# A change to a kernel

A Trainium2 kernel in raw Bass. Each change is traced through the code before it is run; then its result is given, and at the end why.

## The inputs

From the reference program:

~~~python
kernel_name = 'mk_xattn_ffn_d1_seqx_r4_75c39f'
~~~

The reference program's inputs, by name, type and shape:

~~~text
x: float32 [8, 256, 512]
ctx_2048: float32 [8, 256, 512]
L0_xattn_theta_w: float32 [128, 256]
L0_xattn_theta_b: float32 [128]
L0_xattn_phi_w: float32 [128, 256]
L0_xattn_phi_b: float32 [128]
L0_xattn_g_w: float32 [128, 256]
L0_xattn_g_b: float32 [128]
L0_xattn_ln_gamma: float32 [128, 512]
L0_xattn_ln_beta: float32 [128, 512]
L0_xattn_out_w: float32 [256, 128]
L0_xattn_out_b: float32 [256]
L0_ffn_gate_w: float32 [32, 512]
L0_ffn_w_gate: float32 [32, 512, 192]
L0_ffn_w_up: float32 [32, 512, 192]
L0_ffn_w_down: float32 [32, 192, 512]
~~~

## The kernel

This version passes the check below. Parts that the changes do not touch are left out, as marked.

~~~python
from contextlib import ExitStack
import concourse.bass as bass
from concourse import mybir
F32 = mybir.dt.float32
ALU = mybir.AluOpType
ACT = mybir.ActivationFunctionType
AX_X = mybir.AxisListType.X
P = 128
EPS = 1e-5
TOPK = 8
LOWEST = -3.0e38
F32R = mybir.dt.float32r
BF16 = mybir.dt.bfloat16
I32 = mybir.dt.int32
def build(nc, x, ctx2, theta_w, theta_b, phi_w, phi_b, g_w, g_b, gamma, beta, out_w, out_b,
          gate_w, w_gate, w_up, w_down, out):
    NB, D, T = x.shape
    L = theta_w.shape[0]
    E, H, I = w_gate.shape
    U = D // P
    NG = NB * U
    TC = T // P
    HC = H // P
    I2 = I - P
    assert L == P and H == T
    TOK = NB * D
    REGION = TOK + P
    NT = TOK * TOPK // P + E
    SPARE = E * REGION
    WCOLS = HC * 2 * I + 2 * H
    GU_END, DA_END = HC * 2 * I, HC * 2 * I + H
# ... lines 32 to 34 left out
    with ExitStack() as es:
        def sb(name, shape, dt=F32):
            return es.enter_context(nc.sbuf_tensor(name, shape, dt))
        def sem(name):
            return es.enter_context(nc.semaphore(name))
        bank = [es.enter_context(nc.psum_tensor(f"bank{i}", [P, 512], F32)) for i in range(8)]
        THETA, PHI, GPROJ, ATT = 4, 5, 6, 7
# ... lines 42 to 73 left out
        xg = prob[:, 0:2, :]
        y_sb = prob[:, 2:4, :]
# ... lines 76 to 98 left out
        ones_b = sb("ones_b", [P, P], BF16)
        rowbase_i = sb("rowbase_i", [P, E], I32)
        rowbase = sb("rowbase", [P, E])
        lane_i = sb("lane_i", [P, 1], I32)
        lane = sb("lane", [P, 1])
        tile_no_i = sb("tile_no_i", [E, NT], I32)
        tile_no = sb("tile_no", [E, NT])
        neg_half = sb("neg_half", [P, U])
# ... lines 107 to 120 left out
        wsum = sb("wsum", [P, U])
        wrec = sb("wrec", [P, U])
        zero_rows = sb("zero_rows", [P, H])
        pad_slot = sb("pad_slot", [P, E], I32)
        pad_now = [sb(f"pad_now{i}", [P, 1], I32) for i in range(2)]
        n_col = sb("n_col", [E, 1])
        n_cmp = sb("n_cmp", [E, TOK // P])
        n_tile0 = sb("n_tile0", [E, 1])
        n_tile = sb("n_tile", [E, 1], BF16)
        cum_col = sb("cum_col", [E, 1])
        cum_row = sb("cum_row", [1, E], I32)
# ... lines 132 to 136 left out
        x_row = sb("x_row", [1, NT], I32)
        expert_of = sb("expert_of", [1, NT], I32)
        half_of = sb("half_of", [1, NT], I32)
        w_raw = sb("w_raw", [P, 2, WCOLS])
        w_hi = sb("w_hi", [P, 2, WCOLS], F32R)
        w_lo = sb("w_lo", [P, 2, WCOLS], F32R)
# ... lines 143 to 147 left out
        x_sorted = nc.dram_tensor("x_sorted", [SPARE + P, H], F32, kind="Internal").ap()
        y_sorted = nc.dram_tensor("y_sorted", [NT * P, H], F32, kind="Internal").ap()
# ... lines 150 to 159 left out
        var1_ready varh_ready var2_ready consts_i consts_f
        count_done n_col_ready n_cmp_ready n_tile0_ready n_tile_ready cum_done cum_ready past_ready owner_done
        owner_ready row_f_ready tables_ready
        pad_copied pad_zeroed hi_split expert_ready gu_done xT_done xT_hi_ready xT_lo_ready sil_ready act_ready
        actT_done aT_hi_ready aT_lo_ready aB_hi_ready y_done y_evac
        dve_passed pool_passed sp_passed combined out_stored before_done delta_ready y_key_ready y_key8_ready y_slots_ready""".split()
        S = {n: sem(n) for n in names}
        raw_loaded = [sem("raw_loaded0"), sem("raw_loaded1")]
        xg_loaded = [sem("xg_loaded0"), sem("xg_loaded1")]
        y_stored = [sem("y_stored0"), sem("y_stored1")]
        y_got_loaded = [sem("y_got_loaded0"), sem("y_got_loaded1")]
        block = es.enter_context(nc.Block())
        def wait(eng, name, value):
            if type(value) is not int or value > 0:
                eng.wait_ge(S[name], value)
        def wait_apart(eng, passed, *waits):
            for on, value in waits:
                if type(value) is not int or value > 0:
                    eng.wait_ge(on, value)
                    eng.sem_inc(S[passed], 1)
        def run_steps(eng, step):
            step(-1, False, False, True)
            step(0, False, True, True)
            step(1, True, True, True)
            with eng.Fori(2, NB - 1) as b:
                step(b, True, True, True)
            step(NB - 1, True, True, False)
            step(NB, True, False, False)
        def run_tiles(eng, step):
            step(0, 0, False, True, False)
            step(1, 1, True, True, False)
            step(2, 0, True, True, False)
            with eng.Fori(1, NT // 2 - 1) as pair:
                step(2 * pair + 1, 1, True, True, True)
                step(2 * pair + 2, 0, True, True, True)
            step(NT - 1, 1, True, False, True)
            step(NT, 0, True, False, True)
        def half(j, odd):
            return j // 2 if type(j) is int else (j - odd) // 2
        @block.sync
        def _(sp):
            def load_batch(b):
                sp.dma_start(x_all[:, bass.ds(U * b, U), :], x_v[:, bass.ds(U * b, U), :]).then_inc(S["batch_loaded"], 16)
                sp.dma_start(ctx_all[:, bass.ds(U * b, U), :], ctx_v[:, bass.ds(U * b, U), :]).then_inc(S["batch_loaded"], 16)
            load_batch(0)
            with sp.Fori(1, NB) as b:
                sp.wait_ge(S["batch_loaded"], 32 * b)
                load_batch(b)
            sp.wait_ge(S["tables_ready"], 2)
            sp.wait_ge(S["scattered"], 16 * U * TOPK * NB)
            sp.wait_ge(S["spare_zeroed"], 16)
            def load_tile(j, s, first):
                e = sp.value_load(expert_of[0:1, bass.ds(j, 1)], min_val=0, max_val=E - 1)
                row = sp.value_load(x_row[0:1, bass.ds(j, 1)], min_val=0, max_val=SPARE)
                wait_apart(sp, "sp_passed", (S["expert_ready"], e + 1), (S["xT_done"], 0 if first else j - 1))
                sp.dma_start(xg[:, s, :], x_sorted[bass.ds(row, P), :]).then_inc(xg_loaded[s], 16)
            def store_tile(j, s):
                wait_apart(sp, "sp_passed", (S["y_evac"], j + 1))
                sp.dma_start(y_sorted[bass.ds(P * j, P), :], y_sb[:, s, :]).then_inc(y_stored[s], 16)
            load_tile(0, 0, True)
            load_tile(1, 1, True)
            with sp.Fori(1, NT // 2) as pair:
                for s in range(2):
                    load_tile(2 * pair + s, s, False)
                    store_tile(2 * pair + s - 2, s)
            for s in range(2):
                store_tile(NT - 2 + s, s)
            for g in range(NG):
                sp.wait_ge(S["combined"], TOPK * (g + 1))
                sp.dma_start(out_v[:, g, :], x_all[:, g, :]).then_inc(S["out_stored"], 16)
            sp.wait_ge(S["out_stored"], 16 * NG)
        @block.gpsimd
        def _(pool):
            pool.memset(ident[:], 0.0).then_inc(S["const_zero"], 1)
            pool.memset(mean_mat[:], 1.0 / P).then_inc(S["const_ready"], 1)
            pool.memset(eps[:], EPS).then_inc(S["const_ready"], 1)
            pool.wait_ge(S["const_zero"], 1)
            pool.affine_select(out=ident[:], in_=ident[:], compare_op=ALU.not_equal, fill=1.0, base=0,
                               pattern=[[-1, P]], channel_multiplier=1).then_inc(S["const_ready"], 1)
            pool.memset(ones_b[:], 1.0).then_inc(S["const_ready"], 1)
            pool.memset(neg_half[:], -0.5).then_inc(S["const_ready"], 1)
            pool.memset(mask_sum[:], 0.0).then_inc(S["const_ready"], 1)
            pool.memset(zero_rows[:], 0.0).then_inc(S["const_ready"], 1)
            pool.iota(rowbase_i[:], [[REGION, E]], base=0, channel_multiplier=0).then_inc(S["consts_i"], 1)
            pool.iota(lane_i[:], [[0, 1]], base=0, channel_multiplier=1).then_inc(S["consts_i"], 1)
            pool.iota(tile_no_i[:], [[1, NT]], base=0, channel_multiplier=0).then_inc(S["consts_i"], 1)
            pool.wait_ge(S["const_ready"], 7)
            pool.wait_ge(S["consts_i"], 3)
            pool.affine_select(out=tri[:], in_=ones_b[:], compare_op=ALU.is_gt, fill=0.0, base=0,
                               pattern=[[1, P]], channel_multiplier=-1).then_inc(S["consts_f"], 1)
            pool.affine_select(out=tri_incl[:], in_=ones_b[0:E, 0:E], compare_op=ALU.is_ge, fill=0.0, base=0,
                               pattern=[[1, E]], channel_multiplier=-1).then_inc(S["consts_f"], 1)
            pool.tensor_copy(rowbase[:], rowbase_i[:]).then_inc(S["consts_f"], 1)
            pool.tensor_copy(lane[:], lane_i[:]).then_inc(S["consts_f"], 1)
            pool.tensor_copy(tile_no[:], tile_no_i[:]).then_inc(S["consts_f"], 1)
            pool.dma_start(x_sorted[SPARE:SPARE + P, :], zero_rows[:]).then_inc(S["spare_zeroed"], 16)
            def load_raw(e, s):
                gate_up = w_raw[:, s, 0:GU_END].rearrange("p (c i) -> p c i", c=HC)
                pool.dma_start(gate_up[:, :, 0:I], w_gate[bass.ds(e, 1), :, :].rearrange("a (c p) i -> p (a c) i", p=P)).then_inc(raw_loaded[s], 16)
                pool.dma_start(gate_up[:, :, I:2 * I], w_up[bass.ds(e, 1), :, :].rearrange("a (c p) i -> p (a c) i", p=P)).then_inc(raw_loaded[s], 16)
                pool.dma_start(w_raw[:, s, GU_END:DA_END], w_down[bass.ds(e, 1), 0:P, :].rearrange("a p h -> (a p) h")).then_inc(raw_loaded[s], 16)
                for at in (0, I2):
                    pool.dma_start(w_raw[at:at + I2, s, DA_END:WCOLS], w_down[bass.ds(e, 1), P:I, :].rearrange("a p h -> (a p) h")).then_inc(raw_loaded[s], 16)
            load_raw(0, 0)
            load_raw(1, 1)
            def pow_rstd(var, out_, ready, n, done):
                pool.wait_ge(S[ready], n)
                pool.tensor_tensor(out_, var, neg_half[:, 0:var.shape[1]], ALU.pow).then_inc(S[done], 1)
            def add_ctx(b):
                pool.wait_ge(S["xn1_ready"], b + 1)
                pool.wait_ge(S["batch_loaded"], 32 * b + 32)
                xs = x_all[:, bass.ds(U * b, U), :]
                pool.tensor_tensor(xs, xs, ctx_all[:, bass.ds(U * b, U), :], ALU.add).then_inc(S["xc_ready"], 1)
            def scatter(b, u):
                wait_apart(pool, "pool_passed", (S["slots_ready"], b + 1))
                for k in range(TOPK):
                    pool.indirect_dma_start(out=x_sorted, out_offset=bass.IndirectOffsetOnAxis(ap=slots[:, u, k:k + 1], axis=0),
                                            in_=xn2[:, u, :], in_offset=None).then_inc(S["scattered"], 16)
            def step(b, prev, cur, nxt, old=True):
                if nxt:
                    pow_rstd(var1[:], rstd1[:], "var1_ready", b + 2, "rstd1_ready")
                if prev and old:
                    scatter(b - 2, 0)
                if prev:
                    pow_rstd(varh[:], rstdh[:], "varh_ready", b, "rstdh_ready")
                if prev and old:
                    scatter(b - 2, 1)
                if cur:
                    add_ctx(b)
                if prev:
                    pow_rstd(var2[:], rstd2[:], "var2_ready", b, "rstd2_ready")
            step(-1, False, False, True)
            step(0, False, True, True)
            step(1, True, True, True, old=False)
            with pool.Fori(2, NB - 1) as b:
                step(b, True, True, True)
            step(NB - 1, True, True, False)
            step(NB, True, False, False)
            for u in range(U):
                scatter(NB - 1, u)
            def zero_padding(e, s):
                wait_apart(pool, "pool_passed", (S["pad_zeroed"], 16 * e - 16))
                pool.tensor_copy(pad_now[s][:], pad_slot[:, bass.ds(e, 1)]).then_inc(S["pad_copied"], 1)
                wait_apart(pool, "pool_passed", (S["pad_copied"], e + 1))
                pool.indirect_dma_start(out=x_sorted, out_offset=bass.IndirectOffsetOnAxis(ap=pad_now[s][:], axis=0),
                                        in_=zero_rows[:], in_offset=None).then_inc(S["pad_zeroed"], 16)
            def split(e, s, pair, reuse, more):
                free = pool.value_load(cum_row[0:1, bass.ds(e - 2, 1)], min_val=1, max_val=NT) if reuse else 0
                wait_apart(pool, "pool_passed", (raw_loaded[s], 80 * pair + 80), (S["y_done"], free))
                pool.tensor_copy(w_hi[:, s, :], w_raw[:, s, :]).then_inc(S["hi_split"], 1)
                pool.wait_ge(S["hi_split"], e + 1)
                pool.wait_ge(S["pad_zeroed"], 16 * e + 16)
                pool.tensor_tensor(w_lo[:, s, :], w_raw[:, s, :], w_hi[:, s, :].bitcast(F32), ALU.subtract).then_inc(S["expert_ready"], 1)
                if more:
                    pool.wait_ge(S["expert_ready"], e + 1)
                    load_raw(e + 2, s)
            pool.wait_ge(S["tables_ready"], 2)
            for s in range(2):
                zero_padding(s, s)
                split(s, s, 0, False, True)
            with pool.Fori(1, E // 2 - 1) as pair:
                for s in range(2):
                    zero_padding(2 * pair + s, s)
                    split(2 * pair + s, s, pair, True, True)
            for s in range(2):
                zero_padding(E - 2 + s, s)
                split(E - 2 + s, s, E // 2 - 1, True, False)
            pool.wait_ge(y_stored[0], 16 * (NT // 2))
            pool.wait_ge(y_stored[1], 16 * (NT // 2))
            pool.wait_ge(S["y_slots_ready"], 1)
            for g in range(NG):
                if g >= 2:
                    pool.wait_ge(S["combined"], TOPK * (g - 1))
                for k in range(TOPK):
                    pool.indirect_dma_start(out=y_got[:, g % 2, k, :], out_offset=None, in_=y_sorted,
                                            in_offset=bass.IndirectOffsetOnAxis(ap=slots_all[:, g, k:k + 1], axis=0)).then_inc(y_got_loaded[g % 2], 16)
        @block.scalar
        def _(act_e):
# ... lines 338 to 343 left out
            act_e.dma_start(ph_b[:], phi_b.rearrange("(l a) -> l a", a=1)).then_inc(S["vec_loaded"], 16)
            act_e.dma_start(gb_row[:], g_b.rearrange("(a l) -> a l", a=1).to_broadcast([P, L])).then_inc(S["vec_loaded"], 16)
            with nc.allow_non_contiguous_dma(reason="256 biases, once"):
                act_e.dma_start(o_b[:], out_b.rearrange("(u p) -> p u", p=P)).then_inc(S["vec_loaded"], 16)
# ... lines 348 to 351 left out
            def step(b, prev, cur, nxt):
                if cur:
                    if prev:
                        act_e.wait_ge(S["pt_done"], TC * b)
                    for t in range(TC):
                        act_e.wait_ge(S["rowmax_ready"], TC * b + t + 1)
                        act_e.activation(prob[:, t, :], bank[t][:], ACT.Exp, bias=nmax[:, t:t + 1],
                                         accum_out=esum[:, t:t + 1]).then_inc(S["exp_ready"], 1)
                if prev:
                    act_e.wait_ge(S["hB_ready"], b)
                    wait(act_e, "outp_done", U * b - U)
                    act_e.activation(hR[:], hB[:], ACT.Relu).then_inc(S["h_ready"], 1)
                if nxt:
                    if cur:
                        act_e.wait_ge(S["scores_done"], TC * b + TC)
                    act_e.wait_ge(S["theta_done"], b + 2)
                    act_e.activation(thX[:], bank[THETA][:], ACT.Identity, bias=th_b[:]).then_inc(S["theta_ready"], 1)
                    act_e.wait_ge(S["phi_done"], b + 2)
                    act_e.activation(phX[:], bank[PHI][:], ACT.Identity, bias=ph_b[:]).then_inc(S["phi_ready"], 1)
                if cur:
                    if prev:
                        act_e.wait_ge(S["pv_done"], b)
                    for s in (0, 2):
                        act_e.wait_ge(S["pt_done"], TC * b + s + 1)
                        act_e.activation(probT[:, s, :], bank[s % 2][:], ACT.Copy).then_inc(S["pt_act"], 1)
                if prev:
                    for u in range(U):
                        act_e.wait_ge(S["xnT_done"], U * b - U + u + 1)
                        wait(act_e, "logits_done", U * b - U)
                        act_e.activation(xnTb[:, u, :, :], bank[2 + u][:].rearrange("p (c t) -> p c t", c=HC), ACT.Copy).then_inc(S["xnT_ready"], 1)
                    act_e.wait_ge(S["zl_ready"], b)
                    wait(act_e, "hit_w_ready", b - 1)
                    act_e.activation(ez[:], zl[:], ACT.Exp).then_inc(S["ez_ready"], 1)
            run_steps(act_e, step)
            def xT_hi_part(j, s, first):
                act_e.wait_ge(S["xT_done"], j + 1)
                if not first:
                    act_e.wait_ge(S["gu_done"], j - 1)
                act_e.activation(xT_hi[:, s, :], bank[s][:], ACT.Copy).then_inc(S["xT_hi_ready"], 1)
            def ffn(j, s, prev, nxt, old):
                o = 1 - s
                if prev:
                    act_e.wait_ge(S["actT_done"], j)
                    if old:
                        act_e.wait_ge(S["y_done"], j - 2)
                    act_e.activation(aA_hi[:, o, :], bank[4 + o][:, 0:P], ACT.Copy).then_inc(S["aT_hi_ready"], 1)
                    act_e.activation(aB[0:I2, o, :], bank[4 + o][0:I2, P:2 * P], ACT.Copy).then_inc(S["aB_hi_ready"], 1)
                if not (type(j) is int and j == NT):
                    act_e.wait_ge(S["gu_done"], j + 1)
                    if old:
                        act_e.wait_ge(S["act_ready"], j - 1)
                    act_e.activation(sil[:, s, :], bank[2 + s][:, 0:I], ACT.Silu).then_inc(S["sil_ready"], 1)
                if nxt:
                    xT_hi_part(j + 1, o, not prev)
                if prev:
                    act_e.wait_ge(S["y_done"], j)
                    if old:
                        act_e.wait_ge(y_stored[o], 16 * half(j - 1, o))
                    act_e.activation(y_sb[:, o, :], bank[6 + o][:], ACT.Copy).then_inc(S["y_evac"], 1)
            xT_hi_part(0, 0, True)
            run_tiles(act_e, ffn)
        @block.vector
        def _(dve):
            for k in range(3):
                dve.wait_ge(S["wT_done"], k + 1)
                dve.tensor_copy(projT[:, k, :, :], bank[k][:, 0:U * L].rearrange("p (u l) -> p u l", u=U)).then_inc(S["wT_ready"], 1)
            dve.wait_ge(S["wT_done"], 5)
            dve.tensor_copy(outT[:], bank[3][:, 0:D]).then_inc(S["wT_ready"], 1)
            dve.tensor_copy(gateT[:], bank[4][:, 0:HC * E].rearrange("p (c e) -> p c e", c=HC)).then_inc(S["wT_ready"], 1)
            dve.wait_ge(S["vec_loaded"], 16 * 6)
            dve.wait_ge(S["consts_f"], 5)
            def step(b, prev, cur, nxt):
                if nxt:
                    wait_apart(dve, "dve_passed", (S["batch_loaded"], 32 * b + 64))
                    for u in range(U):
                        dve.bn_stats(bn1[:, u, :], x_all[:, bass.ds(U * b + U + u, 1), :].rearrange("p a t -> p (a t)")).then_inc(S["bn1_done"], 1)
                    wait_apart(dve, "dve_passed", (S["bn1_done"], U * b + 2 * U))
                    for u in range(U):
                        m = dve.bn_aggr(mv1[:, u, :], bn1[:, u, :])
                    m.then_inc(S["mv1_ready"], 1)
                    dve.wait_ge(S["mv1_ready"], b + 2)
                    dve.tensor_scalar(var1[:], mv1[:, :, 1], EPS, None, ALU.add).then_inc(S["var1_ready"], 1)
                if cur:
                    for t in range(TC):
# ... lines 436 to 484 left out
                if prev:
# ... lines 486 to 530 left out
                    dve.tensor_tensor(wk_all[:, bass.ds(U * b - U, U), :], wk[:],
                                      wrec[:].rearrange("p (u a) -> p u a", a=1).to_broadcast([P, U, TOPK]), ALU.mult).then_inc(S["w_ready"], 1)
                if cur:
                    dve.wait_ge(S["pv_done"], b + 1)
                    dve.bn_stats(bnO[:], bank[ATT][:]).then_inc(S["bnO_done"], 1)
                    wait_apart(dve, "dve_passed", (S["bnO_done"], b + 1))
                    dve.bn_aggr(mvO[:], bnO[:]).then_inc(S["bnO_ready"], 1)
                if nxt:
                    dve.wait_ge(S["g_done"], b + 2)
                    dve.tensor_tensor(gX[:], bank[GPROJ][:].rearrange("p (s l) -> p s l", s=TC),
                                      gb_row[:].rearrange("p (a l) -> p a l", a=1).to_broadcast([P, TC, L]), ALU.add).then_inc(S["gx_ready"], 1)
                if cur:
                    dve.wait_ge(S["mm1_done"], b + 1)
                    dve.wait_ge(S["bnO_ready"], b + 1)
                    dve.tensor_copy(mu[:], bank[PHI][:, 0:1]).then_inc(S["mu_ready"], 1)
                    dve.wait_ge(S["mu_ready"], b + 1)
                    dve.tensor_tensor(dmu[:], mvO[:, 0:1], mu[:], ALU.subtract).then_inc(S["dmu_ready"], 1)
                    dve.wait_ge(S["dmu_ready"], b + 1)
                    dve.scalar_tensor_tensor(vO[:], dmu[:], dmu[:], mvO[:, 1:2], ALU.mult, ALU.add).then_inc(S["v_ready"], 1)
            run_steps(dve, step)
            dve.wait_ge(S["w_ready"], NB)
            dve.wait_ge(S["count_done"], 2)
            dve.scalar_tensor_tensor(pad_slot[:], bank[0][:, 0:E], lane[:], rowbase[:], ALU.add, ALU.add).then_inc(S["tables_ready"], 1)
            dve.tensor_copy(n_col[:], bank[1][0:E, 0:1]).then_inc(S["n_col_ready"], 1)
            dve.wait_ge(S["n_col_ready"], 1)
            dve.tensor_scalar(n_cmp[:], tile_no[:, 0:TOK // P], float(P), n_col[:], ALU.mult, ALU.is_lt).then_inc(S["n_cmp_ready"], 1)
            dve.wait_ge(S["n_cmp_ready"], 1)
            dve.tensor_reduce(n_tile0[:], n_cmp[:], AX_X, ALU.add).then_inc(S["n_tile0_ready"], 1)
            dve.wait_ge(S["n_tile0_ready"], 1)
            dve.tensor_scalar(n_tile[:], n_tile0[:], 1.0, None, ALU.max).then_inc(S["n_tile_ready"], 1)
            dve.tensor_scalar(n_tile_b[:], ones_b[0:E, :], n_tile0[:], 1.0, ALU.mult, ALU.max).then_inc(S["n_tile_ready"], 1)
            dve.wait_ge(S["cum_done"], 1)
            dve.tensor_copy(cum_col[:], bank[2][0:E, 0:1]).then_inc(S["cum_ready"], 1)
            dve.tensor_copy(cum_row[:], bank[3][0:1, 0:E]).then_inc(S["cum_ready"], 1)
            dve.wait_ge(S["cum_ready"], 2)
            dve.tensor_scalar(past[:], tile_no[:], cum_col[:], None, ALU.is_ge).then_inc(S["past_ready"], 1)
            dve.wait_ge(S["owner_done"], 1)
            dve.tensor_copy(owner[:], bank[4][0:1, 0:NT]).then_inc(S["owner_ready"], 1)
            dve.tensor_scalar(owner_row[:], bank[4][0:1, 0:NT], float(REGION), None, ALU.mult).then_inc(S["owner_ready"], 1)
            dve.tensor_tensor(tile_in[:], tile_no[0:1, :], bank[5][0:1, 0:NT], ALU.subtract).then_inc(S["owner_ready"], 1)
            dve.wait_ge(S["owner_ready"], 3)
            dve.tensor_scalar(expert_of[:], owner[:], float(E - 1), None, ALU.min).then_inc(S["owner_ready"], 1)
            dve.scalar_tensor_tensor(row_f[:], tile_in[:], float(P), owner_row[:], ALU.mult, ALU.add).then_inc(S["row_f_ready"], 1)
            dve.wait_ge(S["owner_ready"], 4)
            dve.tensor_scalar(half_of[:], expert_of[:], 1, None, ALU.bitwise_and)
            dve.wait_ge(S["row_f_ready"], 1)
            dve.tensor_scalar(x_row[:], row_f[:], float(SPARE), None, ALU.min).then_inc(S["tables_ready"], 1)
            def xT_lo_part(j, s, first):
                dve.wait_ge(S["xT_hi_ready"], j + 1)
                if not first:
                    dve.wait_ge(S["gu_done"], j - 1)
                dve.tensor_tensor(xT_lo[:, s, :], bank[s][:], xT_hi[:, s, :].bitcast(F32), ALU.subtract).then_inc(S["xT_lo_ready"], 1)
            def ffn(j, s, prev, nxt, old):
                o = 1 - s
                if prev:
                    dve.wait_ge(S["aT_hi_ready"], j)
                    if old:
                        dve.wait_ge(S["y_done"], j - 2)
                    dve.wait_ge(S["aB_hi_ready"], j)
                    dve.tensor_tensor(aA_lo[:, o, :], bank[4 + o][:, 0:P], aA_hi[:, o, :].bitcast(F32), ALU.subtract)
                    dve.tensor_tensor(aB[I2:2 * I2, o, :], bank[4 + o][0:I2, P:2 * P], aB[0:I2, o, :].bitcast(F32), ALU.subtract).then_inc(S["aT_lo_ready"], 1)
                if not (type(j) is int and j == NT):
                    dve.wait_ge(S["sil_ready"], j + 1)
                    if old:
                        dve.wait_ge(S["actT_done"], j - 1)
                    dve.tensor_tensor(act[:, s, :], sil[:, s, :], bank[2 + s][:, I:2 * I], ALU.mult).then_inc(S["act_ready"], 1)
                if nxt:
                    xT_lo_part(j + 1, o, not prev)
            dve.wait_ge(S["before_done"], 1)
            dve.scalar_tensor_tensor(delta[:], bank[6][:, 0:E], float(P), rowbase[:], ALU.mult, ALU.subtract).then_inc(S["delta_ready"], 1)
            dve.wait_ge(S["delta_ready"], 1)
            dve.tensor_tensor(key_all[:], key_all[:], delta[:].rearrange("p (a e) -> p a e", a=1).to_broadcast([P, NG, E]), ALU.add).then_inc(S["y_key_ready"], 1)
            dve.wait_ge(S["y_key_ready"], 1)
            for g in range(NG):
                m = dve.max(y_key8[:, g, :], key_all[:, g, :])
            m.then_inc(S["y_key8_ready"], 1)
            dve.wait_ge(S["y_key8_ready"], 1)
            dve.tensor_scalar(slots_all[:], y_key8[:], -1.0, None, ALU.add).then_inc(S["y_slots_ready"], 1)
            xT_lo_part(0, 0, True)
            run_tiles(dve, ffn)
            for g in range(NG):
                dve.wait_ge(y_got_loaded[g % 2], 16 * TOPK * (g // 2 + 1))
                for k in range(TOPK):
                    if k:
                        dve.wait_ge(S["combined"], TOPK * g + k)
                    dve.scalar_tensor_tensor(x_all[:, g, :], y_got[:, g % 2, k, :], wk_all[:, g, k:k + 1], x_all[:, g, :],
                                             ALU.mult, ALU.add).then_inc(S["combined"], 1)
        @block.tensor
        def _(pe):
            pe.wait_ge(S["const_ready"], 7)
            pe.wait_ge(S["consts_f"], 5)
            pe.wait_ge(S["proj_loaded"], 48)
            for k in range(3):
                for u in range(U):
# ... lines 625 to 634 left out
            pe.wait_ge(S["wT_ready"], 5)
            def step(b, prev, cur, nxt):
                if cur:
                    pe.wait_ge(S["theta_ready"], b + 1)
# ... lines 639 to 680 left out
                    def pv(s):
                        pe.wait_ge(S["pt_act" if s % 2 == 0 else "pt_dve"], 2 * b + s // 2 + 1)
                        return pe.matmul(bank[ATT][:], gX[:, s, :], probT[:, s, :], start=(s == 0), stop=(s == TC - 1))
# ... lines 684 to 723 left out
            pe.wait_ge(S["past_ready"], 1)
            pe.wait_ge(S["key0_ready"], NB)
            pe.matmul(bank[4][0:1, 0:NT], ones_b[0:E, 0:1], past[:], start=True, stop=True)
            pe.matmul(bank[5][0:1, 0:NT], n_tile[:], past[:], start=True, stop=True).then_inc(S["owner_done"], 1)
            pe.matmul(bank[6][:, 0:E], n_tile_b[:], tri[0:E, 0:E], start=True, stop=True).then_inc(S["before_done"], 1)
            pe.wait_ge(S["tables_ready"], 2)
            def transpose_x(j, s, pair, first):
                pe.wait_ge(xg_loaded[s], 16 * pair + 16)
                if not first:
                    pe.wait_ge(S["xT_lo_ready"], j - 1)
                for c in range(HC):
                    m = pe.transpose(bank[s][:, c * P:(c + 1) * P], xg[:, s, c * P:(c + 1) * P], ident[:])
                m.then_inc(S["xT_done"], 1)
            def ffn(j, s, prev, nxt, old):
                o = 1 - s
                if prev:
                    pe.wait_ge(S["act_ready"], j)
                    if old:
                        pe.wait_ge(S["aT_lo_ready"], j - 2)
                    pe.transpose(bank[4 + o][:, 0:P], act[:, o, 0:P], ident[:])
                    pe.transpose(bank[4 + o][0:I2, P:2 * P], act[:, o, P:I], ident[:]).then_inc(S["actT_done"], 1)
                if not (type(j) is int and j == NT):
                    e = pe.value_load(expert_of[0:1, bass.ds(j, 1)], min_val=0, max_val=E - 1)
                    h = pe.value_load(half_of[0:1, bass.ds(j, 1)], min_val=0, max_val=1)
                    pe.wait_ge(S["expert_ready"], e + 1)
                    pe.wait_ge(S["xT_hi_ready"], j + 1)
                    if old:
                        pe.wait_ge(S["act_ready"], j - 1)
                    out_gu = bank[2 + s][:, 0:2 * I]
                    def gate_up(w, c):
                        return w[:, bass.ds(h, 1), c * 2 * I:(c + 1) * 2 * I].rearrange("p a i -> p (a i)")
                    for c in range(HC):
                        pe.matmul(out_gu, xT_hi[:, s, c * P:(c + 1) * P], gate_up(w_hi, c), start=(c == 0), stop=False)
                        pe.matmul(out_gu, xT_hi[:, s, c * P:(c + 1) * P], gate_up(w_lo, c), start=False, stop=False)
                    pe.wait_ge(S["xT_lo_ready"], j + 1)
                    for c in range(HC):
                        m = pe.matmul(out_gu, xT_lo[:, s, c * P:(c + 1) * P], gate_up(w_hi, c), start=False, stop=(c == HC - 1))
                    m.then_inc(S["gu_done"], 1)
                if nxt:
                    transpose_x(j + 1, o, half(j + 1, o), not prev)
                if prev:
                    h = pe.value_load(half_of[0:1, bass.ds(j - 1, 1)], min_val=0, max_val=1)
                    pe.wait_ge(S["aT_hi_ready"], j)
                    pe.wait_ge(S["aT_lo_ready"], j)
                    if old:
                        pe.wait_ge(S["y_evac"], j - 2)
                    def down(w, rows, lo, hi):
                        return w[0:rows, bass.ds(h, 1), lo:hi].rearrange("p a i -> p (a i)")
                    out_y = bank[6 + o][:]
                    pe.matmul(out_y, aA_hi[:, o, :], down(w_hi, P, GU_END, DA_END), start=True, stop=False)
                    pe.matmul(out_y, aA_hi[:, o, :], down(w_lo, P, GU_END, DA_END), start=False, stop=False)
                    pe.matmul(out_y, aB[0:I2, o, :], down(w_lo, I2, DA_END, WCOLS), start=False, stop=False)
                    pe.matmul(out_y, aA_lo[:, o, :], down(w_hi, P, GU_END, DA_END), start=False, stop=False)
                    pe.matmul(out_y, aB[:, o, :], down(w_hi, P, DA_END, WCOLS), start=False, stop=True).then_inc(S["y_done"], 1)
            transpose_x(0, 0, 0, True)
            run_tiles(pe, ffn)
_INS = ['x', 'ctx_2048', 'L0_xattn_theta_w', 'L0_xattn_theta_b', 'L0_xattn_phi_w', 'L0_xattn_phi_b', 'L0_xattn_g_w', 'L0_xattn_g_b',
        'L0_xattn_ln_gamma', 'L0_xattn_ln_beta', 'L0_xattn_out_w', 'L0_xattn_out_b', 'L0_ffn_gate_w', 'L0_ffn_w_gate', 'L0_ffn_w_up',
        'L0_ffn_w_down']
_OUTS = [((8, 256, 512), 'float32')]
def kernel(**inputs):
# ... lines 785 to 790 left out
    for name in _INS:
        a = _np.ascontiguousarray(inputs[name])
        arrays[f"in_{name}_dram"] = a
        args.append(nc.dram_tensor(f"in_{name}_dram", a.shape, _mybir.dt.from_np(a.dtype), kind="ExternalInput").ap())
    for i, (shape, dtype) in enumerate(_OUTS):
        dt = _mybir.dt.from_np(_np.dtype(dtype))
        args.append(nc.dram_tensor(f"out_{i}_dram", shape, dt, kind="ExternalOutput").ap())
# ... lines 798 to 802 left out
~~~

## The check

Each version is built for the chip and then run in the instruction-level simulator with its race detector on. The run must end, and the outputs must be finite and agree with the reference within bounds. A version can fail by a data race, a semaphore race, a deadlock, NaN or inf, wrong values, a read of memory that it has not written, or a refusal by the build. The simulator fills memory that was never written with NaN and refuses most reads of bytes that still belong to an earlier tile. The race detector takes semaphore waits and drains, with what follows from them, as order. Queue order serves between TensorE's matmuls and transposes, except in the row-tile case below; on another engine it does not order a compute instruction's write after an earlier compute instruction's read, whatever the distance. It also counts as data races, when nothing orders them, two engines on one PSUM bank and 32-partition quadrant, reads included; two matmuls from different row tiles of one tiling mode into one bank and quadrant; and two Pool instructions in which different Q7 cores both read or both write the same 16 partitions, the cores being counted from each operand's start partition. A wait on an engine's compute instruction covers its earlier compute instructions. Most reads of SBUF or PSUM bytes last written under another tensor's name are refused, padding included.

## Change 1, to the kernel above

~~~diff
--- before.py
+++ after.py
@@ -99,8 +99,6 @@
         ones_b = sb("ones_b", [P, P], BF16)
         rowbase_i = sb("rowbase_i", [P, E], I32)
         rowbase = sb("rowbase", [P, E])
-        lane_i = sb("lane_i", [P, 1], I32)
-        lane = sb("lane", [P, 1])
         tile_no_i = sb("tile_no_i", [E, NT], I32)
         tile_no = sb("tile_no", [E, NT])
         neg_half = sb("neg_half", [P, U])
@@ -121,8 +119,7 @@
         wsum = sb("wsum", [P, U])
         wrec = sb("wrec", [P, U])
         zero_rows = sb("zero_rows", [P, H])
-        pad_slot = sb("pad_slot", [P, E], I32)
-        pad_now = [sb(f"pad_now{i}", [P, 1], I32) for i in range(2)]
+        pad_row = sb("pad_row", [1, E], I32)
         n_col = sb("n_col", [E, 1])
         n_cmp = sb("n_cmp", [E, TOK // P])
         n_tile0 = sb("n_tile0", [E, 1])
@@ -160,9 +157,9 @@
         var1_ready varh_ready var2_ready consts_i consts_f
         count_done n_col_ready n_cmp_ready n_tile0_ready n_tile_ready cum_done cum_ready past_ready owner_done
         owner_ready row_f_ready tables_ready
-        pad_copied pad_zeroed hi_split expert_ready gu_done xT_done xT_hi_ready xT_lo_ready sil_ready act_ready
+        pad_first pad_zeroed hi_split expert_ready gu_done xT_done xT_hi_ready xT_lo_ready sil_ready act_ready
         actT_done aT_hi_ready aT_lo_ready aB_hi_ready y_done y_evac
-        dve_passed pool_passed sp_passed combined out_stored before_done delta_ready y_key_ready y_key8_ready y_slots_ready""".split()
+        dve_passed pool_passed act_passed combined out_stored before_done delta_ready y_key_ready y_key8_ready y_slots_ready""".split()
         S = {n: sem(n) for n in names}
         raw_loaded = [sem("raw_loaded0"), sem("raw_loaded1")]
         xg_loaded = [sem("xg_loaded0"), sem("xg_loaded1")]
@@ -189,9 +186,11 @@
             step(0, 0, False, True, False)
             step(1, 1, True, True, False)
             step(2, 0, True, True, False)
-            with eng.Fori(1, NT // 2 - 1) as pair:
+            with eng.Fori(1, NT // 2 - 2) as pair:
                 step(2 * pair + 1, 1, True, True, True)
                 step(2 * pair + 2, 0, True, True, True)
+            step(NT - 3, 1, True, True, True)
+            step(NT - 2, 0, True, True, True)
             step(NT - 1, 1, True, False, True)
             step(NT, 0, True, False, True)
         def half(j, odd):
@@ -201,29 +200,33 @@
             def load_batch(b):
                 sp.dma_start(x_all[:, bass.ds(U * b, U), :], x_v[:, bass.ds(U * b, U), :]).then_inc(S["batch_loaded"], 16)
                 sp.dma_start(ctx_all[:, bass.ds(U * b, U), :], ctx_v[:, bass.ds(U * b, U), :]).then_inc(S["batch_loaded"], 16)
+            def load_raw(e, s):
+                gate_up = w_raw[:, s, 0:GU_END].rearrange("p (c i) -> p c i", c=HC)
+                sp.dma_start(gate_up[:, :, 0:I], w_gate[bass.ds(e, 1), :, :].rearrange("a (c p) i -> p (a c) i", p=P)).then_inc(raw_loaded[s], 16)
+                sp.dma_start(gate_up[:, :, I:2 * I], w_up[bass.ds(e, 1), :, :].rearrange("a (c p) i -> p (a c) i", p=P)).then_inc(raw_loaded[s], 16)
+                sp.dma_start(w_raw[:, s, GU_END:DA_END], w_down[bass.ds(e, 1), 0:P, :].rearrange("a p h -> (a p) h")).then_inc(raw_loaded[s], 16)
+                for at in (0, I2):
+                    sp.dma_start(w_raw[at:at + I2, s, DA_END:WCOLS], w_down[bass.ds(e, 1), P:I, :].rearrange("a p h -> (a p) h")).then_inc(raw_loaded[s], 16)
             load_batch(0)
-            with sp.Fori(1, NB) as b:
+            sp.wait_ge(S["batch_loaded"], 32)
+            load_batch(1)
+            load_raw(0, 0)
+            load_raw(1, 1)
+            with sp.Fori(2, NB) as b:
                 sp.wait_ge(S["batch_loaded"], 32 * b)
                 load_batch(b)
+            for e in (2, 3):
+                sp.wait_ge(S["expert_ready"], e - 1)
+                load_raw(e, e % 2)
+            sp.wait_ge(S["const_ready"], 7)
             sp.wait_ge(S["tables_ready"], 2)
-            sp.wait_ge(S["scattered"], 16 * U * TOPK * NB)
-            sp.wait_ge(S["spare_zeroed"], 16)
-            def load_tile(j, s, first):
-                e = sp.value_load(expert_of[0:1, bass.ds(j, 1)], min_val=0, max_val=E - 1)
-                row = sp.value_load(x_row[0:1, bass.ds(j, 1)], min_val=0, max_val=SPARE)
-                wait_apart(sp, "sp_passed", (S["expert_ready"], e + 1), (S["xT_done"], 0 if first else j - 1))
-                sp.dma_start(xg[:, s, :], x_sorted[bass.ds(row, P), :]).then_inc(xg_loaded[s], 16)
-            def store_tile(j, s):
-                wait_apart(sp, "sp_passed", (S["y_evac"], j + 1))
-                sp.dma_start(y_sorted[bass.ds(P * j, P), :], y_sb[:, s, :]).then_inc(y_stored[s], 16)
-            load_tile(0, 0, True)
-            load_tile(1, 1, True)
-            with sp.Fori(1, NT // 2) as pair:
+            for e in range(E):
+                row = sp.value_load(pad_row[0:1, e:e + 1], min_val=0, max_val=SPARE - P)
+                sp.dma_start(x_sorted[bass.ds(row, P), :], zero_rows[:]).then_inc(S["pad_first" if e < 2 else "pad_zeroed"], 16)
+            with sp.Fori(2, E // 2) as pair:
                 for s in range(2):
-                    load_tile(2 * pair + s, s, False)
-                    store_tile(2 * pair + s - 2, s)
-            for s in range(2):
-                store_tile(NT - 2 + s, s)
+                    sp.wait_ge(S["expert_ready"], 2 * pair + s - 1)
+                    load_raw(2 * pair + s, s)
             for g in range(NG):
                 sp.wait_ge(S["combined"], TOPK * (g + 1))
                 sp.dma_start(out_v[:, g, :], x_all[:, g, :]).then_inc(S["out_stored"], 16)
@@ -241,27 +244,16 @@
             pool.memset(mask_sum[:], 0.0).then_inc(S["const_ready"], 1)
             pool.memset(zero_rows[:], 0.0).then_inc(S["const_ready"], 1)
             pool.iota(rowbase_i[:], [[REGION, E]], base=0, channel_multiplier=0).then_inc(S["consts_i"], 1)
-            pool.iota(lane_i[:], [[0, 1]], base=0, channel_multiplier=1).then_inc(S["consts_i"], 1)
             pool.iota(tile_no_i[:], [[1, NT]], base=0, channel_multiplier=0).then_inc(S["consts_i"], 1)
             pool.wait_ge(S["const_ready"], 7)
-            pool.wait_ge(S["consts_i"], 3)
+            pool.wait_ge(S["consts_i"], 2)
             pool.affine_select(out=tri[:], in_=ones_b[:], compare_op=ALU.is_gt, fill=0.0, base=0,
                                pattern=[[1, P]], channel_multiplier=-1).then_inc(S["consts_f"], 1)
             pool.affine_select(out=tri_incl[:], in_=ones_b[0:E, 0:E], compare_op=ALU.is_ge, fill=0.0, base=0,
                                pattern=[[1, E]], channel_multiplier=-1).then_inc(S["consts_f"], 1)
             pool.tensor_copy(rowbase[:], rowbase_i[:]).then_inc(S["consts_f"], 1)
-            pool.tensor_copy(lane[:], lane_i[:]).then_inc(S["consts_f"], 1)
             pool.tensor_copy(tile_no[:], tile_no_i[:]).then_inc(S["consts_f"], 1)
             pool.dma_start(x_sorted[SPARE:SPARE + P, :], zero_rows[:]).then_inc(S["spare_zeroed"], 16)
-            def load_raw(e, s):
-                gate_up = w_raw[:, s, 0:GU_END].rearrange("p (c i) -> p c i", c=HC)
-                pool.dma_start(gate_up[:, :, 0:I], w_gate[bass.ds(e, 1), :, :].rearrange("a (c p) i -> p (a c) i", p=P)).then_inc(raw_loaded[s], 16)
-                pool.dma_start(gate_up[:, :, I:2 * I], w_up[bass.ds(e, 1), :, :].rearrange("a (c p) i -> p (a c) i", p=P)).then_inc(raw_loaded[s], 16)
-                pool.dma_start(w_raw[:, s, GU_END:DA_END], w_down[bass.ds(e, 1), 0:P, :].rearrange("a p h -> (a p) h")).then_inc(raw_loaded[s], 16)
-                for at in (0, I2):
-                    pool.dma_start(w_raw[at:at + I2, s, DA_END:WCOLS], w_down[bass.ds(e, 1), P:I, :].rearrange("a p h -> (a p) h")).then_inc(raw_loaded[s], 16)
-            load_raw(0, 0)
-            load_raw(1, 1)
             def pow_rstd(var, out_, ready, n, done):
                 pool.wait_ge(S[ready], n)
                 pool.tensor_tensor(out_, var, neg_half[:, 0:var.shape[1]], ALU.pow).then_inc(S[done], 1)
@@ -288,42 +280,29 @@
                     add_ctx(b)
                 if prev:
                     pow_rstd(var2[:], rstd2[:], "var2_ready", b, "rstd2_ready")
+            def split(e, s, pair, reuse):
+                free = pool.value_load(cum_row[0:1, bass.ds(e - 2, 1)], min_val=1, max_val=NT) if reuse else 0
+                wait_apart(pool, "pool_passed", (raw_loaded[s], 80 * pair + 80), (S["y_done"], free))
+                hi = w_hi[:, s, :].rearrange("p (a h) -> p a h", h=H)
+                pool.tensor_tensor(hi, w_raw[:, s, :].rearrange("p (a h) -> p a h", h=H),
+                                   zero_rows[:].rearrange("p (a h) -> p a h", a=1).to_broadcast([P, WCOLS // H, H]), ALU.add).then_inc(S["hi_split"], 1)
+                pool.wait_ge(S["hi_split"], e + 1)
+                pool.tensor_tensor(w_lo[:, s, :], w_raw[:, s, :], w_hi[:, s, :].bitcast(F32), ALU.subtract).then_inc(S["expert_ready"], 1)
             step(-1, False, False, True)
             step(0, False, True, True)
+            split(0, 0, 0, False)
             step(1, True, True, True, old=False)
+            split(1, 1, 0, False)
             with pool.Fori(2, NB - 1) as b:
                 step(b, True, True, True)
             step(NB - 1, True, True, False)
             step(NB, True, False, False)
             for u in range(U):
                 scatter(NB - 1, u)
-            def zero_padding(e, s):
-                wait_apart(pool, "pool_passed", (S["pad_zeroed"], 16 * e - 16))
-                pool.tensor_copy(pad_now[s][:], pad_slot[:, bass.ds(e, 1)]).then_inc(S["pad_copied"], 1)
-                wait_apart(pool, "pool_passed", (S["pad_copied"], e + 1))
-                pool.indirect_dma_start(out=x_sorted, out_offset=bass.IndirectOffsetOnAxis(ap=pad_now[s][:], axis=0),
-                                        in_=zero_rows[:], in_offset=None).then_inc(S["pad_zeroed"], 16)
-            def split(e, s, pair, reuse, more):
-                free = pool.value_load(cum_row[0:1, bass.ds(e - 2, 1)], min_val=1, max_val=NT) if reuse else 0
-                wait_apart(pool, "pool_passed", (raw_loaded[s], 80 * pair + 80), (S["y_done"], free))
-                pool.tensor_copy(w_hi[:, s, :], w_raw[:, s, :]).then_inc(S["hi_split"], 1)
-                pool.wait_ge(S["hi_split"], e + 1)
-                pool.wait_ge(S["pad_zeroed"], 16 * e + 16)
-                pool.tensor_tensor(w_lo[:, s, :], w_raw[:, s, :], w_hi[:, s, :].bitcast(F32), ALU.subtract).then_inc(S["expert_ready"], 1)
-                if more:
-                    pool.wait_ge(S["expert_ready"], e + 1)
-                    load_raw(e + 2, s)
             pool.wait_ge(S["tables_ready"], 2)
-            for s in range(2):
-                zero_padding(s, s)
-                split(s, s, 0, False, True)
-            with pool.Fori(1, E // 2 - 1) as pair:
+            with pool.Fori(1, E // 2) as pair:
                 for s in range(2):
-                    zero_padding(2 * pair + s, s)
-                    split(2 * pair + s, s, pair, True, True)
-            for s in range(2):
-                zero_padding(E - 2 + s, s)
-                split(E - 2 + s, s, E // 2 - 1, True, False)
+                    split(2 * pair + s, s, pair, True)
             pool.wait_ge(y_stored[0], 16 * (NT // 2))
             pool.wait_ge(y_stored[1], 16 * (NT // 2))
             pool.wait_ge(S["y_slots_ready"], 1)
@@ -383,13 +362,25 @@
                     wait(act_e, "hit_w_ready", b - 1)
                     act_e.activation(ez[:], zl[:], ACT.Exp).then_inc(S["ez_ready"], 1)
             run_steps(act_e, step)
+            act_e.wait_ge(S["tables_ready"], 2)
+            act_e.wait_ge(S["scattered"], 16 * U * TOPK * NB)
+            act_e.wait_ge(S["spare_zeroed"], 16)
+            act_e.wait_ge(S["pad_first"], 16 * 2)
+            def load_tile(j, s):
+                row = act_e.value_load(x_row[0:1, bass.ds(j, 1)], min_val=0, max_val=SPARE)
+                act_e.dma_start(xg[:, s, :], x_sorted[bass.ds(row, P), :]).then_inc(xg_loaded[s], 16)
             def xT_hi_part(j, s, first):
                 act_e.wait_ge(S["xT_done"], j + 1)
                 if not first:
                     act_e.wait_ge(S["gu_done"], j - 1)
                 act_e.activation(xT_hi[:, s, :], bank[s][:], ACT.Copy).then_inc(S["xT_hi_ready"], 1)
+            def store_tile(j, s):
+                wait_apart(act_e, "act_passed", (S["y_evac"], j + 1))
+                act_e.dma_start(y_sorted[bass.ds(P * j, P), :], y_sb[:, s, :]).then_inc(y_stored[s], 16)
             def ffn(j, s, prev, nxt, old):
                 o = 1 - s
+                if old:
+                    store_tile(j - 2, s)
                 if prev:
                     act_e.wait_ge(S["actT_done"], j)
                     if old:
@@ -403,13 +394,20 @@
                     act_e.activation(sil[:, s, :], bank[2 + s][:, 0:I], ACT.Silu).then_inc(S["sil_ready"], 1)
                 if nxt:
                     xT_hi_part(j + 1, o, not prev)
+                    if not (type(j) is int and j + 3 >= NT):
+                        load_tile(j + 3, o)
                 if prev:
                     act_e.wait_ge(S["y_done"], j)
                     if old:
                         act_e.wait_ge(y_stored[o], 16 * half(j - 1, o))
                     act_e.activation(y_sb[:, o, :], bank[6 + o][:], ACT.Copy).then_inc(S["y_evac"], 1)
+            load_tile(0, 0)
+            load_tile(1, 1)
+            act_e.wait_ge(S["pad_zeroed"], 16 * (E - 2))
             xT_hi_part(0, 0, True)
+            load_tile(2, 0)
             run_tiles(act_e, ffn)
+            store_tile(NT - 1, 1)
         @block.vector
         def _(dve):
             for k in range(3):
@@ -419,7 +417,7 @@
             dve.tensor_copy(outT[:], bank[3][:, 0:D]).then_inc(S["wT_ready"], 1)
             dve.tensor_copy(gateT[:], bank[4][:, 0:HC * E].rearrange("p (c e) -> p c e", c=HC)).then_inc(S["wT_ready"], 1)
             dve.wait_ge(S["vec_loaded"], 16 * 6)
-            dve.wait_ge(S["consts_f"], 5)
+            dve.wait_ge(S["consts_f"], 4)
             def step(b, prev, cur, nxt):
                 if nxt:
                     wait_apart(dve, "dve_passed", (S["batch_loaded"], 32 * b + 64))
@@ -550,7 +548,7 @@
             run_steps(dve, step)
             dve.wait_ge(S["w_ready"], NB)
             dve.wait_ge(S["count_done"], 2)
-            dve.scalar_tensor_tensor(pad_slot[:], bank[0][:, 0:E], lane[:], rowbase[:], ALU.add, ALU.add).then_inc(S["tables_ready"], 1)
+            dve.tensor_tensor(pad_row[:], bank[0][0:1, 0:E], rowbase[0:1, :], ALU.add).then_inc(S["tables_ready"], 1)
             dve.tensor_copy(n_col[:], bank[1][0:E, 0:1]).then_inc(S["n_col_ready"], 1)
             dve.wait_ge(S["n_col_ready"], 1)
             dve.tensor_scalar(n_cmp[:], tile_no[:, 0:TOK // P], float(P), n_col[:], ALU.mult, ALU.is_lt).then_inc(S["n_cmp_ready"], 1)
@@ -618,7 +616,7 @@
         @block.tensor
         def _(pe):
             pe.wait_ge(S["const_ready"], 7)
-            pe.wait_ge(S["consts_f"], 5)
+            pe.wait_ge(S["consts_f"], 4)
             pe.wait_ge(S["proj_loaded"], 48)
             for k in range(3):
                 for u in range(U):
@@ -736,15 +734,17 @@
                 m.then_inc(S["xT_done"], 1)
             def ffn(j, s, prev, nxt, old):
                 o = 1 - s
-                if prev:
+                if not (type(j) is int and j == NT):
+                    e = pe.value_load(expert_of[0:1, bass.ds(j, 1)], min_val=0, max_val=E - 1)
+                    h = pe.value_load(half_of[0:1, bass.ds(j, 1)], min_val=0, max_val=1)
+                if prev:
+                    h_prev = pe.value_load(half_of[0:1, bass.ds(j - 1, 1)], min_val=0, max_val=1)
                     pe.wait_ge(S["act_ready"], j)
                     if old:
                         pe.wait_ge(S["aT_lo_ready"], j - 2)
                     pe.transpose(bank[4 + o][:, 0:P], act[:, o, 0:P], ident[:])
                     pe.transpose(bank[4 + o][0:I2, P:2 * P], act[:, o, P:I], ident[:]).then_inc(S["actT_done"], 1)
                 if not (type(j) is int and j == NT):
-                    e = pe.value_load(expert_of[0:1, bass.ds(j, 1)], min_val=0, max_val=E - 1)
-                    h = pe.value_load(half_of[0:1, bass.ds(j, 1)], min_val=0, max_val=1)
                     pe.wait_ge(S["expert_ready"], e + 1)
                     pe.wait_ge(S["xT_hi_ready"], j + 1)
                     if old:
@@ -762,13 +762,12 @@
                 if nxt:
                     transpose_x(j + 1, o, half(j + 1, o), not prev)
                 if prev:
-                    h = pe.value_load(half_of[0:1, bass.ds(j - 1, 1)], min_val=0, max_val=1)
                     pe.wait_ge(S["aT_hi_ready"], j)
                     pe.wait_ge(S["aT_lo_ready"], j)
                     if old:
                         pe.wait_ge(S["y_evac"], j - 2)
                     def down(w, rows, lo, hi):
-                        return w[0:rows, bass.ds(h, 1), lo:hi].rearrange("p a i -> p (a i)")
+                        return w[0:rows, bass.ds(h_prev, 1), lo:hi].rearrange("p a i -> p (a i)")
                     out_y = bank[6 + o][:]
                     pe.matmul(out_y, aA_hi[:, o, :], down(w_hi, P, GU_END, DA_END), start=True, stop=False)
                     pe.matmul(out_y, aA_hi[:, o, :], down(w_lo, P, GU_END, DA_END), start=False, stop=False)
~~~

### Trace

1. Hunks in order.
 - `lane_i`, `lane`, `pad_slot`, `pad_now` are dropped; `pad_row` [1, E] int32 comes in.
 - Semaphores: `pad_copied` becomes `pad_first`, `sp_passed` becomes `act_passed`.
 - `run_tiles`: the loop ends one pair earlier, and steps NT-3 and NT-2 are unrolled.
 - SP: takes over `load_raw` and the padding writes; loses `load_tile` and `store_tile`.
 - Pool: loses the lane constants (`consts_i` 3 to 2, `consts_f` 5 to 4), `load_raw` and `zero_padding`. `split` moves partly into the batch steps, and its copy becomes an add of `zero_rows`.
 - Scalar: gains `load_tile` (xg, `xg_loaded`) and `store_tile` (y_sb, `y_stored`).
 - Vector: `pad_row` replaces `pad_slot`; constant wait becomes 4.
 - Tensor: constant wait becomes 4; register loads move ahead, with `h_prev` for `down`.

2. Shapes. NB=8, D=256, T=512, so U=2, TC=HC=4, TOK=2048, REGION=2176, NT=128+E. The full-128-row `aB` with halves of I2 rows gives I2=64, I=192, WCOLS=1536+1024=2560 and WCOLS//H=5. The new view of `w_raw[:, s, :]` as 5 blocks of 512 is exact. The added SBUF is tiny and other tensors shrink.

3. Constant counts. `consts_i` is raised by the rowbase and tile_no iotas: 2. `consts_f` is raised by tri, tri_incl, rowbase and tile_no: 4. `const_ready` has mean_mat, eps, ident select, ones_b, neg_half, mask_sum and zero_rows: 7. All waits agree.

4. Are the padding rows right? The old address was bank[0] + lane + rowbase; the new start is bank[0] row 0 + rowbase, with 128 consecutive rows, so lane is reproduced. The largest start is (E-1)·2176+2048 = SPARE-128, the value_load bound. A scatter goes below an expert's count and a pad at or above it, so the rows are disjoint. The `tables_ready` wait of 2 covers the `pad_row` write, and `const_ready` 7 covers `zero_rows`. This is sound.

5. Can tile 0 or 1 be loaded before its padding? Every expert has at least one tile, so tile 1 belongs to expert 0 or 1. `act_e.wait_ge(S["pad_first"], 16 * 2)` needs both DMAs in full. Later loads follow `pad_zeroed` at 16(E-2), the exact total. `scattered` and `spare_zeroed` are also awaited on Scalar. Closed.

6. Raw weights. SP loads experts 0 and 1, then waits `expert_ready` 1 before loading expert 2 into slot 0, and 2 before expert 3 into slot 1. In the loop, pair 2, s=0 waits 3 and loads expert 4: expert 2's split has read slot 0. The last, E-1, waits E-2. Each `raw_loaded[s]` gets 5·16=80 per load, and only one group per slot is in flight. Pool waits 80·pair+80. Could SP and Pool block each other? Pool's first two splits need only SP's early loads, and SP's pads need tables from Vector, which needs the Pool batch steps. No cycle appears there.

7. Split operands. The add has both inputs and output in SBUF on Pool, with the same partitions for each core. `zero_rows` was awaited by `const_ready` 7 on Pool. The low part waits `hi_split` e+1. Rewriting w_hi slot 0 for expert 2 follows `raw_loaded[0]`≥160, which follows expert 0's `expert_ready`, and `y_done` ≥ cum_row[0] for the Tensor reads. `half_of` gives the slot as before. Closed.

8. The xg reuse on Scalar. `load_tile(2, 0)` follows `xT_hi_part(0, 0, True)`, which waits `xT_done` 1, so transpose 0 has read slot 0. At step j, `xT_hi_part(j + 1, o, ...)` waits `xT_done` j+2, then tile j+3 goes to slot o, which has the same parity. j=0 loads tile 3 into slot 1; j=3 loads 6 into slot 0; j=NT-4 loads NT-1 into slot 1. The loop runs pairs 1 to NT/2-3, so its last j is NT-4. The unrolled NT-3 and NT-2 skip the load by `j + 3 >= NT`. All NT loads are issued once.

9. The first load into `prob` bytes: `tables_ready` 2 comes from Vector after its batch steps. The lines that tie those to every prob read are partly left out; the printed `pt_done` waits cover three of the four last transposes. Nothing is decided against it here.

10. The stores: is each of the NT tiles stored? The only places are `if old: store_tile(j - 2, s)` at the head of `ffn`, and `store_tile(NT - 1, 1)` at the end. Flags from `run_tiles`:
 - `step(0, 0, False, True, False)`: old False, no store.
 - `step(1, 1, True, True, False)`: no store; the tail evacuates tile 0 and raises `y_evac` to 1.
 - `step(2, 0, True, True, False)`: old is the fifth argument, False. Tile 0's store would be j-2=0 here, and it is not issued. The tail evacuates tile 1, `y_evac`=2.
 - pair=1, j=3, s=1: old True, `store_tile(1, 1)` waits `y_evac` 2 and issues. `y_stored[1]` becomes 16.
 - j=4 would store tile 2, and so on up to j=NT storing NT-2; then NT-1.
 Tile 0 has no store at all. Before the change SP stored it at pair=1, s=0, as `store_tile(2 * pair + s - 2, s)`.

11. What happens at j=3? Here o=0. After `y_done` 3, Scalar reaches `act_e.wait_ge(y_stored[o], 16 * half(j - 1, o))`. half(2, 0) = 2//2 = 1, so it needs `y_stored[0]` ≥ 16. The only increments of `y_stored[0]` come from stores of even tiles. The first is tile 2, issued at the head of j=4 on the same Scalar queue, behind this wait. The value stays 0, so Scalar stops for ever before evacuating tile 2.

12. Could another engine supply the increment? SP has no store left, and Pool only waits: `pool.wait_ge(y_stored[0], 16 * (NT // 2))`. Even without Scalar's wait, the total would be 16·(NT/2-1), 16 short. SP then waits for `combined`, which Vector raises only after Pool's gathers. The left-out Scalar lines come before its batch steps and cannot store a tile that is not yet computed.

13. Remaining place: the Tensor register loads. `h` for tile j and `h_prev` for tile j-1 are distinct registers, and the tables are awaited by `tables_ready` 2. At j=NT only `h_prev` is loaded and used. The parity choices stay right.

14. Weighing. Data order for padding, raw weights and xg holds on the printed lines. The missing store of tile 0 is certain on every schedule and is met at j=3 as an unmeetable wait. It stops the run before any output could be compared, so wrong values are not the first sign. The forecast is a hang.

Verdict before the run: it deadlocks (chance of passing: 3 in 100).

### Result

The version deadlocked.

~~~text
DeadlockException: Deadlock detected!
simulate(): machine quiescent with 6 timeline(s) still parked — deadlock:
  Core 0: ACT waits for an instruction of its own.
  The program has branches, so an instruction said to be still to come may never run.
  Core 0: ACT is stuck at I-1729 (Activation, kernel.py:403): y_stored0 (Sem216) is 0 and must be >= 16. ACT I-1738 (DMACopy, kernel.py:379) would add 16, but comes 3 instructions after this wait, on the same engine; 2 more instructions would add to it.
  Core 0: PE is stuck at I-3753 (EventSemaphore, just before kernel.py:772): aT_hi_ready (Sem197) is 3 and must be >= 4. ACT I-1691 (Activation, kernel.py:388) adds 1 on each pass of its loop, and ACT is stuck in that loop at I-1729; 5 more instructions would add to it.
  Core 0: DVE is stuck at I-2491 (EventSemaphore, just before kernel.py:588): aT_hi_ready (Sem197) is 3 and must be >= 4. ACT I-1691 (Activation, kernel.py:388) adds 1 on each pass of its loop, and ACT is stuck in that loop at I-1729; 5 more instructions would add to it.
  Core 0: SP is stuck at I-4234 (FusedRegOps, just before kernel.py:205): expert_ready (Sem189) is 2 and must be >= 3. PL I-967 (TensorTensor, kernel.py:290) would add 1, but comes 3 instructions after I-962, where PL is stuck; 1 more instruction would add to it.
  Core 0: PL is stuck at I-962 (EventSemaphore, just before kernel.py:287): y_done (Sem200) is 3 and must be >= 4. PE I-3655 (Matmult, kernel.py:776) adds 1 on each pass of its loop, and PE is stuck in that loop at I-3753; 5 more instructions would add to it.
~~~

## Trying a fix

Steps 10 and 11 found this: ACT I-1729 needs y_stored0 at 16, it is 0, and I-1738 lies behind it; PE, DVE, Pool and SP follow. The repair must store tile 0 at step 2, leaving `run_tiles` flags shared with Tensor and Vector untouched.

~~~diff
--- before.py
+++ after.py
@@ -380,5 +380,5 @@
             def ffn(j, s, prev, nxt, old):
                 o = 1 - s
-                if old:
+                if old or (type(j) is int and j == 2):
                     store_tile(j - 2, s)
                 if prev:
~~~

At step 2 the new store waits for `y_evac` 1, raised at step 1, so it cannot block. Step 3 then finds its 16, later stores keep the parity counts, and each slot ends at 16·(NT/2), which Pool awaits. The patch adds no semaphore or space. The remaining risk is a fault that the early hang hid in later tiles, the expert reuse or the combine, whose buffers partly rest on left-out lines. Chance of passing: 88 in 100.

The patched version passed the check.

The run confirms that storing tile 0 at step 2 ends the hang and that no further fault was hidden, for these inputs; the patched version was not run on a chip. It cures the fault: tile 0's rows now reach `y_sorted`, and both `y_stored` totals come to 16·(NT/2). The added wait on `y_evac` 1 orders that store, and what Scalar issues after it, behind the evacuation of tile 0. Nothing of the change is given up.

## Why change 1 failed

The rule comes from the code: a queue cannot pass a wait whose only increments stand behind it. Before the change the stores were on SP's queue, in SP's own loop, whose stores began with tile 0, so Scalar's wait was served by another engine. A chip should hang too, since there also every increment of `y_stored[0]` stands behind that wait on the same queue (not run).

The trace in hindsight. The forecast of a hang was right. Steps 10 and 11 decided it, and step 12's count holds: NT/2-1 even stores would leave Pool's final wait 16 short. Step 9 rested on left-out lines about reads of `prob`. The patched version keeps those loads and passes, which settles that doubt for the checker.

To carry over. When a store moves from one engine's loop into another engine's pipelined step under an existing flag, list which tile each call stores, peeled calls included, and check that each wait on a store semaphore has the increments for its count ahead of it in that queue, or on another engine that can reach them without passing that wait.
